# A change to a kernel

A Trainium2 kernel in Tile for eight cores. Each change is traced through the code before it is run; then its result is given, and at the end why.

## The inputs

From the reference program:

~~~python
kernel_name = 'mk_adj_resnorm_d1_adj_128_269211'
_drawn_inputs = setup_float32
def setup_float32(seed: int = 0):
    np.random.seed(seed)
    _w = jnp.asarray
    def _rec_inputs():
        import jax
        import jax.numpy as jnp
        _gk = jax.random.key(0)
        x = -9.806e-05 + 1 * jax.random.normal(jax.random.fold_in(_gk, 1), (8192, 128), jnp.float32)
        _a = jax.random.bernoulli(jax.random.fold_in(_gk, 2), 0.00390625, (8192, 8192))
        _a = jnp.logical_or(_a, jnp.eye(8192, dtype=bool))
        _af = _a.astype(jnp.float32)
        _af = _af * jax.random.uniform(jax.random.fold_in(_gk, 3), (8192, 8192), jnp.float32, 0.05, 1)
        adj = _af
        return x, adj
    x, adj = _rec_inputs()
    def _L0_gnn_setup():
        import jax, jax.numpy as jnp
        import numpy as np
        def _lap_mul(A, x):
            d = 1.0 / jnp.sqrt(jnp.sum(A, axis=-1))
            return d[:, None] * (A @ (d[:, None] * x))
        key = jax.random.key(0)
        k1, k2, k3, k4, k5, k6 = jax.random.split(key, 6)
        N, D_IN, D_OUT = (4096, 128, 128)
        x = jax.random.normal(k1, (N, D_IN), dtype=jnp.float32)
        A = jax.random.uniform(k2, (N, N), dtype=jnp.float32)
        s1 = 1.0 / np.sqrt(D_IN)
        W1 = jax.random.uniform(k3, (D_IN, D_OUT), minval=-s1, maxval=s1, dtype=jnp.float32)
        b1 = jax.random.uniform(k4, (D_OUT,), minval=-s1, maxval=s1, dtype=jnp.float32)
        W2 = jax.random.uniform(k5, (D_IN, D_OUT), minval=-s1, maxval=s1, dtype=jnp.float32)
        b2 = jax.random.uniform(k6, (D_OUT,), minval=-s1, maxval=s1, dtype=jnp.float32)
        return {'x': x, 'A': A, 'W1': W1, 'b1': b1, 'W2': W2, 'b2': b2, 'sigma': 1, 'k': 4}
    _L0_gnn_all = _L0_gnn_setup()
    _L0_gnn_in = {k: v for k, v in _L0_gnn_all.items() if k in ('W1', 'b1', 'W2', 'b2', )}
    del _L0_gnn_all
    return {
        "x": x,
        "adj": adj,
        "L0_gnn_W1": _L0_gnn_in["W1"],
        "L0_gnn_b1": _L0_gnn_in["b1"],
        "L0_gnn_W2": _L0_gnn_in["W2"],
        "L0_gnn_b2": _L0_gnn_in["b2"],
    }
def setup_float32(seed=0):
    import zlib
    import numpy as np
    out = dict(_drawn_inputs(seed))
    spreads = {}
    factors = {}
    for name, (base, spread) in spreads.items():
        noise = np.random.default_rng([zlib.crc32(name.encode()), seed]).standard_normal(out[name].shape)
        drawn = base * np.exp(spread * noise) if base else spread * noise
        out[name] = jnp.asarray(drawn.astype(out[name].dtype))
    for name, factor in factors.items():
        out[name] = (out[name] * factor).astype(out[name].dtype)
    return out
def setup_inputs():
    return {k: jnp.asarray(v).astype(jnp.bfloat16) for k, v in setup_float32(0).items()}
~~~

## The kernel

This version passes the check below. Lines that stand in the diff are not repeated here, as marked.

~~~python
import concourse.bass as bass
import concourse.tile as tile
from concourse import mybir
from concourse.masks import make_identity
F32 = mybir.dt.float32
BF16 = mybir.dt.bfloat16
FP16 = mybir.dt.float16
I32 = mybir.dt.int32
U32 = mybir.dt.uint32
U16 = mybir.dt.uint16
# ... lines 11 to 24 stand in the diff
        inc = cc.remote_dma_broadcast_einops(out, in_, remote_sem=recv, repeat=pattern)
        cc.wait_inc(recv, inc, acquire=[out])
def kernel(tc, ins, outs):
# ... lines 28 to 42 stand in the diff
        nc.vector.memset(ones_bf[:], 1.0)
        ones_f = cp.tile([128, 128], F32, name="ones_f")
        nc.vector.memset(ones_f[:], 1.0)
        neghalf = cp.tile([128, 128], F32, name="neghalf")
        nc.vector.memset(neghalf[:], -0.5)
        zero_bf = cp.tile([128, 512], BF16, name="zero_bf")
        nc.vector.memset(zero_bf[:], 0.0)
        ones_row = cp.tile([128, 128], BF16, name="ones_row")
# ... lines 51 to 279 stand in the diff
~~~

## The check

Each version is built for the chip and then run in the instruction-level simulator with its race detector on. The run must end, and the outputs must be finite and agree with the reference within bounds. A version can fail by a data race, a semaphore race, a deadlock, NaN or inf, wrong values, a read of memory that it has not written, or a refusal by the build. The simulator fills memory that was never written with NaN and refuses most reads of bytes that still belong to an earlier tile. Tile gives a tile its slot at its first write; tiles of one tag take their slots in the order in which the code first writes them, while other ready work may be reordered; a deadlock over slots is found when the kernel is built.

## Change 1, to the kernel above

~~~diff
--- before.py
+++ after.py
@@ -11,14 +11,15 @@
 ACTF = mybir.ActivationFunctionType
 OP = mybir.AluOpType
 AX = mybir.AxisListType
+ET = mybir.EngineType
 ALL8 = [list(range(8))]
 NT = 8
-NB = 64
+PE_SUM = (3, 6)
+KB = 1024
+A0, B0, C0, D0 = 0, 16 * KB, 32 * KB, 56 * KB
+DSIZE = 14 * KB
 def input_shard_spec():
-    return {
-        "adj": (("core_a", "core_b", "hbm"), None),
-        "x": (("core_a", "core_b", "hbm"), None),
-    }
+    return {"adj": (("core_a", "core_b", "hbm"), None)}
 def _allgather(tc, out, in_, pattern="R p f -> S p R f"):
     with tc.collective(replica_groups=ALL8, shared_outs=[out], sems=1) as cc:
         (recv,) = cc.sems
@@ -28,15 +29,32 @@
     nc = tc.nc
     adj, x = ins["adj"], ins["x"]
     out = outs[0]
-    adj_t = adj.rearrange("(p t) j -> t p j", t=NT)
-    out_v = out.rearrange("(r p t) d -> p r t d", r=8, p=128)
+    adj_v = adj.rearrange("(G c i q) (R g m) -> G c q g i R m", G=4, c=4, i=32, q=2, R=8, g=4, m=256)
+    out_v = out.rearrange("(r g c i q) d -> c g i r (q d)", r=8, g=4, c=4, i=32, q=2)
+    xt_v = x.rearrange("(r g c i q) d -> g c q i r d", r=8, g=4, c=4, i=32, q=2)
     with (
         tc.sbuf_pool(name="const", bufs=1) as cp,
+        tc.sbuf_pool(name="ov", bufs=1) as ov,
         tc.psum_pool(name="ps", bufs=1) as pp,
         tc.tile_pool(name="dram", bufs=1, space=bass.MemoryType.DRAM) as dp,
     ):
         nc.scalar.preload_act_table_set("natural_log_exp_and_others")
-        AT = cp.tile([128, NB, 1024], BF16, name="AT")
+        pid = nc.scalar.partition_id()
+        AT = cp.tile([128, 32, 1024], U32, name="AT")
+        ATb = AT[:].bitcast(BF16).rearrange("p b (i two) -> p b i two", two=2)
+        xown = cp.tile([128, NT, 128], BF16, name="xown")
+        xo = x[bass.ds(pid * 1024, 1024), :].rearrange("(g c i q) d -> g i c (q d)", g=4, c=4, i=32, q=2)
+        for g in range(4):
+            nc.scalar.dma_start(out=xown[32 * g:32 * g + 32].rearrange("p (c q) d -> p c (q d)", q=2), in_=xo[g])
+        W1 = cp.tile([128, 128], BF16, name="W1")
+        W2 = cp.tile([128, 128], BF16, name="W2")
+        b1c = cp.tile([128, 1], BF16, name="b1c")
+        b1f = cp.tile([128, 1], F32, name="b1f")
+        b2r = cp.tile([128, 128], BF16, name="b2r")
+        nc.scalar.dma_start(out=W1[:], in_=ins["L0_gnn_W1"][:, :])
+        nc.scalar.dma_start(out=W2[:], in_=ins["L0_gnn_W2"][:, :])
+        nc.scalar.dma_start(out=b1c[:], in_=ins["L0_gnn_b1"].rearrange("(p o) -> p o", o=1))
+        nc.scalar.dma_start(out=b2r[:], in_=ins["L0_gnn_b2"].rearrange("(o d) -> o d", o=1).to_broadcast([128, 128]))
         ident = cp.tile([128, 128], BF16, name="ident")
         make_identity(nc, ident[:])
         ones_bf = cp.tile([128, 1], BF16, name="ones_bf")
@@ -51,229 +69,287 @@
         nc.vector.memset(ones_row[:], 1.0)
         lnb = cp.tile([128, 1], F32, name="lnb")
         nc.vector.memset(lnb[:], 1e-5)
-        W1 = cp.tile([128, 128], BF16, name="W1")
-        W2 = cp.tile([128, 128], BF16, name="W2")
-        b1c = cp.tile([128, 1], BF16, name="b1c")
-        b1f = cp.tile([128, 1], F32, name="b1f")
-        b2r = cp.tile([128, 128], BF16, name="b2r")
-        xown = cp.tile([128, NT, 128], BF16, name="xown")
-        nc.scalar.dma_start(out=xown[:], in_=x.rearrange("(p t) d -> p t d", t=NT))
-        nc.scalar.dma_start(out=W1[:], in_=ins["L0_gnn_W1"][:, :])
-        nc.scalar.dma_start(out=W2[:], in_=ins["L0_gnn_W2"][:, :])
-        nc.scalar.dma_start(out=b1c[:], in_=ins["L0_gnn_b1"].rearrange("(p o) -> p o", o=1))
-        nc.scalar.dma_start(out=b2r[:], in_=ins["L0_gnn_b2"].rearrange("(o d) -> o d", o=1).to_broadcast([128, 128]))
-        nc.vector.tensor_copy(b1f[:], b1c[:])
+        io128i = cp.tile([128, 128], I32, name="io128i")
+        nc.gpsimd.iota(io128i[:], pattern=[[1, 128]], base=0, channel_multiplier=0)
+        io128 = cp.tile([128, 128], BF16, name="io128")
+        nc.gpsimd.tensor_copy(io128[:], io128i[:])
+        pi = cp.tile([128, 1], I32, name="pi")
+        nc.gpsimd.iota(pi[:], pattern=[[0, 1]], base=0, channel_multiplier=1)
+        pm = cp.tile([128, 1], I32, name="pm")
+        nc.vector.tensor_scalar(pm[:], pi[:], 31, None, op0=OP.bitwise_and)
+        pf = cp.tile([128, 1], F32, name="pf")
+        nc.vector.tensor_copy(pf[:], pm[:])
+        na1 = cp.tile([128, 1], F32, name="na1")
+        na2 = cp.tile([128, 1], F32, name="na2")
+        nc.vector.tensor_scalar(na1[:], pf[:], 1.0, -1.0, op0=OP.is_ge, op1=OP.mult)
+        nc.vector.tensor_scalar(na2[:], pf[:], 2.0, -1.0, op0=OP.is_ge, op1=OP.mult)
+        qb = cp.tile([128, 4, 8], I32, name="qb")
+        for q in range(4):
+            nc.gpsimd.iota(qb[:, q, :], pattern=[[0, 8]], base=(q % 2) * 4096 + 512 * (q // 2), channel_multiplier=0)
         rsum = cp.tile([128, NT], F32, name="rsum")
         zT = cp.tile([128, 1024], BF16, name="zT")
         nbias = cp.tile([128, NT], F32, name="nbias")
+        eps = cp.tile([128, NT], F32, name="eps")
         d2v = cp.tile([128, NT], F32, name="d2v")
+        idx = cp.tile([128, NT, 4], U32, name="idx")
+        Sall = cp.tile([128, NT, 4], F32, name="Sall")
         acc = pp.tile([128, 1024], F32, name="acc")
+        def wk(name):
+            return pp.tile([128, 1024], F32, name=name, tag="wk", bufs=3)
         def zero_acc(a):
             for h in range(2):
                 nc.tensor.matmul(a[:, h * 512:(h + 1) * 512], ones_row[:], zero_bf[:], start=True, stop=False)
         def inv_sqrt(dst, src, bias=0.0):
             nc.scalar.activation(dst, src, ACTF.Ln, bias=bias)
             nc.scalar.activation(dst, dst, ACTF.Exp, scale=-0.5)
-        with (
-            tc.sbuf_pool(name="p1", bufs=1) as p1,
-            tc.sbuf_pool(name="stgp", bufs=8) as stgp,
-            tc.sbuf_pool(name="junkp", bufs=2) as jp,
-        ):
-            dbc = p1.tile([128, 1024], F32, name="dbc")
-            y1 = [p1.tile([128, 8, 128], BF16, name=f"y1_{t}") for t in range(NT)]
+        def a_block(R, s, u, v):
+            return ATb[:, R * 4 + s // 2, u:v, s % 2]
+        zall = [ov.tile([128, 8, 512], BF16, name=f"zall{h}", offset=A0 + 8 * KB * h) for h in range(2)]
+        y1 = [ov.tile([128, 8, 128], BF16, name=f"y1_{t}", offset=B0 + 2 * KB * t) for t in range(NT)]
+        sel = ov.tile([128, 4, 128], F32, name="sel", offset=D0 + 6 * KB)
+        dbc = [ov.tile([128, 512], F32, name=f"dbc{h}", offset=D0 + 2 * KB * h) for h in range(2)]
+        hT = ov.tile([128, 1024], BF16, name="hT", offset=D0 + 4 * KB)
+        nc.gpsimd.memset(sel[:], 0.0)
+        for G in range(4):
+            nc.vector.tensor_scalar(sel[:, G, G * 32:(G + 1) * 32], io128[:, 0:32], pf[:], None, op0=OP.is_equal)
+        def product1(piece, u, v, last=False):
+            for r in range(8):
+                nc.tensor.matmul(acc[:, u:v], y1[piece][:, r, :], a_block(r, piece, u, v), start=False, stop=last and r == 7)
+        def prod_cols(piece, n):
+            product1(piece, 0, min(n * 128, 512))
+            if n > 4:
+                product1(piece, 512, n * 128)
+        with tc.manual_schedule(engines={ET.PE, ET.Activation, ET.DVE}):
             zero_acc(acc)
-            def product(piece, i0, i1, last):
-                for r in range(8):
-                    for c0 in range(i0 * 128, i1 * 128, 512):
-                        c0e = c0
-                        c1 = min(c0 + 512, i1 * 128)
-                        if c0 // 512 != (c1 - 1) // 512:
-                            mid = (c0 // 512 + 1) * 512
-                            rngs = [(c0, mid), (mid, c1)]
-                        else:
-                            rngs = [(c0, c1)]
-                        for (u, v) in rngs:
-                            nc.tensor.matmul(acc[:, u:v], y1[piece][:, r, :], AT[:, r * 8 + piece, u:v],
-                                             start=False, stop=last and r == 7)
+            junk = ov.tile([128, 2048], BF16, name="junk", offset=A0 + 8 * KB)
+            dgs = [None] * NT
+            def dbc_mm(t):
+                dps = wk("dps")
+                nc.tensor.matmul(dps[:, :128], ones_f[:], dgs[t][:], start=True, stop=True)
+                nc.scalar.activation(dbc[t // 4][:, (t % 4) * 128:(t % 4 + 1) * 128], dps[:, :128], ACTF.Copy)
             for t in range(NT):
-                rs = p1.tile([128, 4], F32, name=f"rs{t}")
-                rps = pp.tile([128, 512], F32, name="rps", tag="misc", bufs=1)
-                for c in range(4):
-                    stg = stgp.tile([128, 2048], BF16, name="stg")
-                    nc.sync.dma_start(out=stg[:], in_=adj_t[t, :, c * 2048:(c + 1) * 2048])
-                    tp = pp.tile([128, 16, 128], BF16, name="tp", tag="wk", bufs=2)
-                    sv = stg[:].rearrange("p (r q t) -> p r t q", r=2, t=NT)
-                    for b in range(16):
-                        nc.tensor.transpose(tp[:, b, :], sv[:, b // 8, b % 8, :], ident[:])
-                    nc.vector.tensor_copy(AT[:, c * 16:(c + 1) * 16, t * 128:(t + 1) * 128], tp[:])
-                    if c < 3:
-                        junk = jp.tile([128, 2048], BF16, name="junk")
-                        nc.scalar.activation(junk[:], stg[:], ACTF.Copy, accum_out=rs[:, c:c + 1])
-                    else:
-                        for b in range(16):
-                            nc.tensor.matmul(rps[:, 0:1], AT[:, c * 16 + b, t * 128:(t + 1) * 128], ones_bf[:],
-                                             start=(b == 0), stop=(b == 15))
-                r1 = p1.tile([128, 1], F32, name=f"r1_{t}")
-                nc.vector.tensor_scalar(r1[:], rps[:, 0:1], rs[:, 0:1], rs[:, 1:2], op0=OP.add, op1=OP.add)
-                nc.vector.tensor_add(rsum[:, t:t + 1], r1[:], rs[:, 2:3])
-                dt_ = p1.tile([128, 1], F32, name=f"d_{t}")
-                inv_sqrt(dt_[:], rsum[:, t:t + 1])
-                ysrc = p1.tile([128, 128], BF16, name=f"ysrc{t}")
-                nc.vector.tensor_scalar(ysrc[:], xown[:, t, :], dt_[:], None, op0=OP.mult)
+                part = ov.tile([128, 4], F32, name=f"part{t}", offset=D0 + 8 * KB + 32 * t)
+                for G in range(4):
+                    n = t * 4 + G
+                    stg = ov.tile([128, 2048], BF16, name=f"stg{n}", offset=C0 + 4 * KB * (n % 6))
+                    for g in range(4):
+                        nc.sync.dma_start(out=stg[32 * g:32 * g + 32, :].rearrange("p (r m) -> p r m", r=8),
+                                          in_=adj_v[G, t // 2, t % 2, g])
+                    i0 = t * 128 + G * 32
+                    nc.vector.transpose(AT[:, :, i0:i0 + 32], stg[:].bitcast(U32).rearrange("p (c i) -> p c i", i=32))
+                    if t not in PE_SUM:
+                        nc.scalar.activation(junk[:], stg[:], ACTF.Copy, accum_out=part[:, G:G + 1])
+                for pc in range(t - 1):
+                    product1(pc, t * 128, (t + 1) * 128)
+                rp = wk("rp")
+                if t in PE_SUM:
+                    for b in range(64):
+                        nc.tensor.matmul(rp[:, 0:1], ATb[:, b // 2, t * 128:(t + 1) * 128, b % 2], ones_bf[:],
+                                         start=(b == 0), stop=(b == 63))
+                else:
+                    for G in range(4):
+                        nc.tensor.matmul(rp[:, 0:1], sel[:, G, :], part[:, G:G + 1], start=(G == 0), stop=(G == 3))
+                dt_ = ov.tile([128, 1], F32, name=f"d_{t}", offset=D0 + 8 * KB + 512 + 32 * t)
+                inv_sqrt(dt_[:], rp[:, 0:1])
+                ysrc = ov.tile([128, 128], BF16, name=f"ysrc{t}", offset=D0 + 9 * KB + 256 * (t % 2))
+                nc.scalar.activation(ysrc[:], xown[:, t, :], ACTF.Copy, scale=dt_[:])
                 _allgather(tc, y1[t][:], ysrc[:])
-                dg = p1.tile([128, 128], F32, name=f"dg{t % 2}")
-                nc.vector.tensor_scalar(dg[:], ident[:], dt_[:], None, op0=OP.mult)
-                dps = pp.tile([128, 512], F32, name="dps", tag="misc", bufs=1)
-                nc.tensor.matmul(dps[:, :128], ones_f[:], dg[:], start=True, stop=True)
-                nc.scalar.activation(dbc[:, t * 128:(t + 1) * 128], dps[:, :128], ACTF.Copy)
+                nc.scalar.activation(rsum[:, t:t + 1], rp[:, 0:1], ACTF.Copy)
+                dgs[t] = ov.tile([128, 128], F32, name=f"dg{t}", offset=D0 + 10 * KB + 512 * (t % 3))
+                nc.gpsimd.tensor_scalar(dgs[t][:], ident[:], dt_[:], None, op0=OP.mult)
                 if t > 0:
-                    product(t - 1, 0, t, False)
-                    for pc in range(t):
-                        product(pc, t, t + 1, False)
-            product(NT - 1, 0, NT, True)
-            hT = p1.tile([128, 1024], BF16, name="hT")
+                    dbc_mm(t - 1)
+                    prod_cols(t - 1, t + 1)
+            dbc_mm(NT - 1)
+            for h in range(2):
+                product1(NT - 1, h * 512, (h + 1) * 512, last=True)
+            b1f_done = nc.vector.tensor_copy(b1f[:], b1c[:])
+            augall = [ov.tile([128, 8, 512], BF16, name=f"augall{h}", offset=B0 + 8 * KB * h) for h in range(2)]
             for h in range(2):
                 sl = slice(h * 512, (h + 1) * 512)
-                nc.vector.tensor_mul(hT[:, sl], acc[:, sl], dbc[:, sl])
-                zp = pp.tile([128, 512], F32, name="zp", tag="wk", bufs=2)
-                nc.tensor.matmul(zp[:], W1[:], hT[:, sl], start=True, stop=True)
-                zl = p1.tile([128, 512], F32, name=f"zl{h}")
-                nc.scalar.activation(zl[:], zp[:], ACTF.Identity, bias=b1f[:])
+                nc.vector.tensor_mul(hT[:, sl], acc[:, sl], dbc[h][:])
+                zp = wk("zp")
+                nc.tensor.matmul(zp[:, :512], W1[:], hT[:, sl], start=True, stop=True)
+                zl = ov.tile([128, 512], F32, name=f"zl{h}", offset=D0 + 6 * KB + 2 * KB * h)
+                nc.scalar.activation(zl[:], zp[:, :512], ACTF.Identity, bias=b1f[:])
                 nc.vector.scalar_tensor_tensor(zT[:, sl], zl[:], 0.1, zl[:], op0=OP.mult, op1=OP.max)
-        with (
-            tc.sbuf_pool(name="p2", bufs=1) as p2,
-            tc.sbuf_pool(name="p2b", bufs=2) as p2b,
-        ):
-            kpool = tc.sbuf_pool(name="kpool", bufs=1)
-            p3 = kpool.__enter__()
-            zall = [p3.tile([128, 8, 512], BF16, name=f"zall{h}") for h in range(2)]
-            augall = [p3.tile([128, 8, 512], BF16, name=f"augall{h}") for h in range(2)]
-            pi = p2.tile([128, 1], I32, name="pi")
-            nc.gpsimd.iota(pi[:], pattern=[[0, 1]], base=0, channel_multiplier=1)
-            pm = p2.tile([128, 1], I32, name="pm")
-            nc.vector.tensor_scalar(pm[:], pi[:], 31, None, op0=OP.bitwise_and)
-            pf = p2.tile([128, 1], F32, name="pf")
-            nc.vector.tensor_copy(pf[:], pm[:])
-            na1 = p2.tile([128, 1], F32, name="na1")
-            na2 = p2.tile([128, 1], F32, name="na2")
-            nc.vector.tensor_scalar(na1[:], pf[:], 1.0, -1.0, op0=OP.is_ge, op1=OP.mult)
-            nc.vector.tensor_scalar(na2[:], pf[:], 2.0, -1.0, op0=OP.is_ge, op1=OP.mult)
-            for h in range(2):
-                sl = slice(h * 512, (h + 1) * 512)
                 _allgather(tc, zall[h][:], zT[:, sl])
-                zsq = p2b.tile([128, 512], F32, name="zsq", bufs=1)
-                nc.vector.tensor_mul(zsq[:], zT[:, sl], zT[:, sl])
-                sp = pp.tile([128, 512], F32, name="sp", tag="wk", bufs=2)
-                nc.tensor.matmul(sp[:], neghalf[:], zsq[:], start=True, stop=True)
-                hi = p2b.tile([128, 512], BF16, name="hi", bufs=1)
-                nc.vector.tensor_copy(hi[:], sp[:])
-                u = p2b.tile([128, 512], F32, name="u", bufs=1)
-                nc.vector.scalar_tensor_tensor(u[:], hi[:], na1[:], sp[:], op0=OP.mult, op1=OP.add)
-                mid = p2b.tile([128, 512], BF16, name="mid", bufs=1)
+                zsq = ov.tile([128, 512], F32, name=f"zsq{h}", offset=D0 + 2 * KB * h)
+                nc.scalar.activation(zsq[:], zT[:, sl], ACTF.Square)
+                sp = wk("sp")
+                nc.tensor.matmul(sp[:, :512], neghalf[:], zsq[:], start=True, stop=True)
+                for k in range(4):
+                    nc.tensor.matmul(sp[:, 512 + k:513 + k], zsq[:, k * 128:(k + 1) * 128], ones_f[:, 0:1], start=True, stop=True)
+                hi = ov.tile([128, 512], BF16, name=f"hi{h}", offset=D0 + 10 * KB)
+                nc.scalar.activation(hi[:], sp[:, :512], ACTF.Copy)
+                u = ov.tile([128, 512], F32, name=f"u{h}", offset=D0 + 6 * KB + 2 * KB * h)
+                nc.vector.scalar_tensor_tensor(u[:], hi[:], na1[:], sp[:, :512], op0=OP.mult, op1=OP.add)
+                mid = ov.tile([128, 512], BF16, name=f"mid{h}", offset=D0 + 11 * KB)
                 nc.vector.tensor_copy(mid[:], u[:])
-                aug = p2b.tile([128, 512], BF16, name="aug")
+                aug = ov.tile([128, 512], BF16, name=f"aug{h}", offset=D0 + 12 * KB + KB * h)
                 nc.vector.scalar_tensor_tensor(aug[:], mid[:], na2[:], u[:], op0=OP.mult, op1=OP.add)
                 for g in range(4):
                     _allgather(tc, augall[h][32 * g:32 * g + 3], aug[32 * g:32 * g + 3, :])
-                bp = pp.tile([128, 512], F32, name="bp", tag="misc", bufs=1)
-                for k in range(4):
-                    nc.tensor.matmul(bp[:, k:k + 1], zsq[:, k * 128:(k + 1) * 128], ones_f[:, 0:1], start=True, stop=True)
-                nc.vector.tensor_scalar(nbias[:, 4 * h:4 * h + 4], bp[:, 0:4], -(1.0 + 2.0 ** -19), -(2.0 ** -13), op0=OP.mult, op1=OP.add)
-                if h == 0:
-                    eps = p2.tile([128, NT], F32, name="eps")
-                nc.vector.tensor_scalar(eps[:, 4 * h:4 * h + 4], bp[:, 0:4], -(2.0 ** -19), -(2.0 ** -13) + 1e-10, op0=OP.mult, op1=OP.add)
-            keys = [p3.tile([128, 2048], F32, name=f"key{q}") for q in range(3)]
+                nc.vector.tensor_scalar(nbias[:, 4 * h:4 * h + 4], sp[:, 512:516], -(1.0 + 2.0 ** -19), -(2.0 ** -13), op0=OP.mult, op1=OP.add)
+                nc.vector.tensor_scalar(eps[:, 4 * h:4 * h + 4], sp[:, 512:516], -(2.0 ** -19), -(2.0 ** -13) + 1e-10, op0=OP.mult, op1=OP.add)
+            keys = [ov.tile([128, 2048], F32, name=f"key{q}", offset=C0 + 8 * KB * q) for q in range(3)]
             for q in range(3):
-                nc.gpsimd.iota(keys[q][:].bitcast(I32), pattern=[[1024, 4], [1, 4], [8, 128]], base=0, channel_multiplier=0)
-            qb = p2.tile([128, 4, 8], I32, name="qb")
-            nc.gpsimd.iota(qb[:], pattern=[[0, 4], [0, 8]], base=0, channel_multiplier=0)
-            for q in range(1, 4):
-                nc.gpsimd.iota(qb[:, q, :], pattern=[[0, 8]], base=(q % 2) * 4096 + 4 * (q // 2), channel_multiplier=0)
+                nc.gpsimd.iota(keys[q][:].bitcast(I32), pattern=[[1024, 4], [1, 512]], base=0, channel_multiplier=0)
+            xtab = dp.tile([8, 8, 128, 128], BF16, name="xtab")
+            xtf = xtab[:].rearrange("r s p d -> (r s p) d")
+            for c in range(4):
+                for q in range(2):
+                    for g in range(4):
+                        nc.sync.dma_start(out=xtab[:, 2 * c + q, 32 * g:32 * g + 32, :].rearrange("r p d -> p r d"),
+                                          in_=xt_v[g, c, q])
             acc2 = pp.tile([128, 1024], F32, name="acc")
             zero_acc(acc2)
-            y2tab = dp.tile([8, 128, NT, 128], BF16, name="y2tab")
-            idx = p2.tile([128, NT, 4], U32, name="idx")
-            Sall = p2.tile([128, NT, 4], F32, name="Sall")
-            xb = p2.tile([128, NT, 128], BF16, name="xb")
-            kc = 0
-            for t in range(NT):
-                cand = p2b.tile([128, 32], F32, name="cand")
-                lhs = zT[:, t * 128:(t + 1) * 128]
-                for q in range(4):
-                    h = q // 2
-                    key = keys[kc % 3]
-                    kc += 1
-                    kv = key[:].bitcast(FP16).rearrange("p (n two) -> p n two", two=2)
-                    kps = [pp.tile([128, 2, 512], F32, name="kp", tag="wk", bufs=2) for _ in range(2)]
-                    for s in range(4):
-                        R = (q % 2) * 4 + s
-                        nc.tensor.matmul(kps[s // 2][:, s % 2, :], lhs, zall[h][:, R, :], start=True, stop=False)
-                    for s in range(4):
-                        R = (q % 2) * 4 + s
-                        nc.tensor.matmul(kps[s // 2][:, s % 2, :], ones_row[32 * s:32 * s + 3, :],
-                                         augall[h][32 * s:32 * s + 3, R, :], start=False, stop=True)
-                    for m in range(2):
-                        nc.scalar.activation(kv[:, m * 1024:(m + 1) * 1024, 1], kps[m][:].rearrange("p a b -> p (a b)"),
-                                             ACTF.Identity, scale=2.0, bias=nbias[:, t:t + 1])
-                    nc.vector.max(out=cand[:, q * 8:(q + 1) * 8], in_=key[:])
+            y2 = [None] * NT
+            xg = [[None] * 4 for _ in range(NT)]
+            dead = AT[:, 0:32:4, :].bitcast(BF16)
+            afb = [None] * NT
+            def product2(n, last=False):
+                s, k = n // 4, n % 4
+                for r in (2 * k, 2 * k + 1):
+                    for hh in range(2):
+                        nc.tensor.matmul(acc2[:, hh * 512:(hh + 1) * 512], y2[s][:, r, :],
+                                         a_block(r, s, hh * 512, (hh + 1) * 512), start=False, stop=False)
+            def small(t, cand):
+                o = D0 + 13 * KB
                 nc.vector.tensor_tensor(cand[:].bitcast(I32), cand[:].bitcast(I32), qb[:].rearrange("p a b -> p (a b)"), op=OP.bitwise_or)
-                top = p2b.tile([128, 8], F32, name="top")
+                top = ov.tile([128, 8], F32, name=f"top{t}", offset=o + 256 + 32 * (t % 2))
                 nc.vector.max(out=top[:], in_=cand[:])
                 tv = top[:].bitcast(U16).rearrange("p (n two) -> p n two", two=2)
                 tk = top[:].bitcast(FP16).rearrange("p (n two) -> p n two", two=2)
-                nc.vector.tensor_copy(idx[:, t, :], tv[:, 0:4, 0])
-                dd = p2b.tile([128, 4], F32, name="dd")
+                dd = ov.tile([128, 4], F32, name=f"dd{t}", offset=o + 320 + 32 * (t % 2))
                 nc.vector.tensor_scalar(dd[:], tk[:, 0:4, 1], -1.0, eps[:, t:t + 1], op0=OP.mult, op1=OP.add)
                 nc.vector.tensor_scalar(dd[:], dd[:], 1e-10, 131072.0, op0=OP.max, op1=OP.min)
+                nc.vector.tensor_copy(idx[:, t, :], tv[:, 0:4, 0])
+                ab = ov.tile([128, 2, 4], I32, name=f"ab{t}", offset=o + 448 + 32 * (t % 2))
+                nc.vector.tensor_scalar(ab[:, 0, :], idx[:, t, :].bitcast(I32), 127, None, op0=OP.bitwise_and)
+                nc.vector.tensor_scalar(ab[:, 1, :], idx[:, t, :].bitcast(I32), 7, None, op0=OP.logical_shift_right)
+                afb[t] = ov.tile([128, 2, 4], F32, name=f"afb{t}", offset=o + 512 + 32 * t)
+                nc.gpsimd.tensor_copy(afb[t][:], ab[:])
+                return dd
+            def chain(t, dd):
+                o = D0 + 13 * KB
                 nc.scalar.activation(dd[:], dd[:], ACTF.Ln)
                 nc.scalar.activation(dd[:], dd[:], ACTF.Exp, scale=0.5)
-                S = Sall[:, t, :]
-                ssum = p2b.tile([128, 1], F32, name="ssum")
-                nc.scalar.activation(S, dd[:], ACTF.Exp, scale=-0.5, accum_out=ssum[:])
+                ssum = ov.tile([128, 1], F32, name=f"ssum{t}", offset=o + 384 + 32 * (t % 2))
+                nc.scalar.activation(Sall[:, t, :], dd[:], ACTF.Exp, scale=-0.5, accum_out=ssum[:])
                 nc.scalar.activation(d2v[:, t:t + 1], rsum[:, t:t + 1], ACTF.Ln, bias=ssum[:])
                 nc.scalar.activation(d2v[:, t:t + 1], d2v[:, t:t + 1], ACTF.Exp, scale=-0.5)
-                ysrc = p2b.tile([128, 128], BF16, name="ysrc")
-                nc.vector.tensor_scalar(ysrc[:], xown[:, t, :], d2v[:, t:t + 1], None, op0=OP.mult)
-                y2 = p2b.tile([128, 8, 128], BF16, name="y2")
-                _allgather(tc, y2[:], ysrc[:])
-                nc.sync.dma_start(out=y2tab[:].rearrange("r p t d -> p r t d")[:, :, t, :], in_=y2[:])
-                for r in range(8):
-                    for hh in range(2):
-                        nc.tensor.matmul(acc2[:, hh * 512:(hh + 1) * 512], y2[:, r, :], AT[:, r * 8 + t, hh * 512:(hh + 1) * 512],
-                                         start=False, stop=False)
+                if t == NT - 1:
+                    d2b = cp.tile([128, NT], BF16, name="d2b")
+                    nc.scalar.activation(d2b[:], d2v[:], ACTF.Copy)
+                    _allgather(tc, D[:], d2b[:])
+                ysrc = ov.tile([128, 128], BF16, name=f"ysrc2{t}", offset=D0 + 12 * KB + 256 * (t % 2))
+                nc.scalar.activation(ysrc[:], xown[:, t, :], ACTF.Copy, scale=d2v[:, t:t + 1])
+                y2[t] = ov.tile([128, 8, 128], BF16, name=f"y2_{t}", offset=D0 + 2 * KB * (t % 2))
+                _allgather(tc, y2[t][:], ysrc[:])
+                for k in range(4):
+                    xg[t][k] = ov.tile([128, 128], BF16, name=f"xg{t}{k}", offset=D0 + 4 * KB + 256 * (t * 4 + k))
+                    nc.gpsimd.indirect_dma_start(out=xg[t][k][:], out_offset=None, in_=xtf,
+                                                 in_offset=bass.IndirectOffsetOnAxis(ap=idx[:, t, k:k + 1], axis=0))
+            def onehots(t):
+                oa = dead[:, 3, (t % 4) * 512:(t % 4) * 512 + 512].rearrange("p (k a) -> p k a", a=128)
+                ob = dead[:, 2, t * 256:t * 256 + 256].rearrange("p (k b) -> p k b", b=64)
+                for k in range(4):
+                    nc.gpsimd.tensor_scalar(oa[:, k, :], io128[:], afb[t][:, 0, k:k + 1], None, op0=OP.is_equal)
+                    nc.gpsimd.tensor_scalar(ob[:, k, :], io128[:, 0:64], afb[t][:, 1, k:k + 1], Sall[:, t, k:k + 1],
+                                            op0=OP.is_equal, op1=OP.mult)
+            def ohaT(t):
+                return dead[:, t // 4, (t % 4) * 512:(t % 4) * 512 + 512]
+            def onehot_t(t):
+                oa = dead[:, 3, (t % 4) * 512:(t % 4) * 512 + 512]
+                tp = wk("tp")
+                tb = tp[:].bitcast(BF16)
+                for k in range(4):
+                    nc.tensor.transpose(tb[:, k * 128:(k + 1) * 128], oa[:, k * 128:(k + 1) * 128], ident[:])
+                nc.scalar.activation(ohaT(t), tb[:, 0:512], ACTF.Copy)
+            D = cp.tile([128, 8, NT], BF16, name="D")
+            OH_BUILD = {16: (0, 1), 20: (2, 3), 24: (4, 5), 28: (6,)}
+            OH_T = {18: 0, 19: 1, 22: 2, 23: 3, 26: 4, 27: 5, 30: 6}
+            pend = {}
+            LAG = 8
+            for n in range(32):
+                t, q = n // 4, n % 4
+                if q == 0:
+                    cand = ov.tile([128, 32], F32, name=f"cand{t}", offset=D0 + 13 * KB + 128 * (t % 2))
+                h = q // 2
+                key = keys[n % 3]
+                kv = key[:].bitcast(FP16).rearrange("p (n two) -> p n two", two=2)
+                lhs = zT[:, t * 128:(t + 1) * 128]
+                kps = [wk("kp") for _ in range(2)]
+                for s in range(4):
+                    R = (q % 2) * 4 + s
+                    nc.tensor.matmul(kps[s // 2][:, (s % 2) * 512:(s % 2) * 512 + 512], lhs, zall[h][:, R, :], start=True, stop=False)
+                for s in range(4):
+                    R = (q % 2) * 4 + s
+                    nc.tensor.matmul(kps[s // 2][:, (s % 2) * 512:(s % 2) * 512 + 512], ones_row[32 * s:32 * s + 3, :],
+                                     augall[h][32 * s:32 * s + 3, R, :], start=False, stop=True)
+                if n >= LAG:
+                    product2(n - LAG)
+                for m in range(2):
+                    nc.scalar.activation(kv[:, m * 1024:(m + 1) * 1024, 1], kps[m][:],
+                                         ACTF.Identity, scale=2.0, bias=nbias[:, t:t + 1])
+                nc.vector.max(out=cand[:, q * 8:(q + 1) * 8], in_=key[:])
+                if q == 1 and t > 0:
+                    chain(t - 1, pend.pop(t - 1))
+                for tt in OH_BUILD.get(n, ()):
+                    onehots(tt)
+                if n in OH_T:
+                    onehot_t(OH_T[n])
+                if q == 3:
+                    pend[t] = small(t, cand)
+            chain(NT - 1, pend.pop(NT - 1))
+            onehots(NT - 1)
+            for n in range(32 - LAG, 32 - LAG + 4):
+                product2(n)
+            onehot_t(NT - 1)
+            xb = ov.tile([128, NT, 128], BF16, name="xb", offset=B0)
+            for t in range(NT):
                 nc.gpsimd.tensor_add(xb[:, t, :], xown[:, t, :], b2r[:])
-            kpool.__exit__(None, None, None)
-            opool = tc.sbuf_pool(name="opool", bufs=2)
-            p4 = opool.__enter__()
-            tabf = y2tab[:].rearrange("r p t d -> (r p t) d")
+            w = ov.tile([128, 32], F32, name="w", offset=B0 + 2 * KB)
+            for hf in range(2):
+                gp = wk("gp")
+                for n in range(16):
+                    t, k = 4 * hf + n // 4, n % 4
+                    nc.tensor.matmul(gp[:, n * 64:(n + 1) * 64], ohaT(t)[:, k * 128:(k + 1) * 128],
+                                     D[:].rearrange("p r s -> p (r s)"), start=True, stop=True)
+                tmp = ov.tile([128, 16, 64], F32, name=f"tmp{hf}", offset=A0 + 4 * KB * hf)
+                nc.vector.tensor_mul(tmp[:].rearrange("p n b -> p (n b)"), gp[:], dead[:, 2, hf * 1024:(hf + 1) * 1024])
+                nc.vector.reduce_sum(w[:, 16 * hf:16 * hf + 16], tmp[:], axis=AX.X)
+            for n in range(28, 32):
+                product2(n)
+            h2 = ov.tile([128, 1024], BF16, name="h2", offset=B0 + 3 * KB)
             for t in range(NT):
                 for k in range(4):
-                    xg = p4.tile([128, 128], BF16, name="xg", bufs=4)
-                    nc.gpsimd.indirect_dma_start(out=xg[:], out_offset=None, in_=tabf,
-                                                 in_offset=bass.IndirectOffsetOnAxis(ap=idx[:, t, k:k + 1], axis=0))
-                    dS = p4.tile([128, 128], BF16, name="dS", bufs=4)
-                    nc.vector.tensor_scalar(dS[:], ident[:], Sall[:, t, k:k + 1], None, op0=OP.mult)
-                    nc.tensor.matmul(acc2[:, t * 128:(t + 1) * 128], xg[:], dS[:],
+                    n = 4 * t + k
+                    dS = ov.tile([128, 128], BF16, name=f"dS{n}", offset=A0 + 8 * KB + 256 * n)
+                    nc.vector.tensor_scalar(dS[:], ident[:], w[:, n:n + 1], None, op0=OP.mult)
+                    nc.tensor.matmul(acc2[:, t * 128:(t + 1) * 128], xg[t][k][:], dS[:],
                                      start=False, stop=(k == 3 and t % 4 == 3))
-            h2 = p4.tile([128, 1024], BF16, name="h2")
-            for hh in range(2):
-                nc.vector.tensor_copy(h2[:, hh * 512:(hh + 1) * 512], acc2[:, hh * 512:(hh + 1) * 512])
             for g in range(4):
-                og = p4.tile([128, 2, 128], BF16, name="og")
+                sl = slice(g * 256, g * 256 + 256)
+                nc.scalar.activation(h2[:, sl], acc2[:, sl], ACTF.Copy)
+            for g in range(4):
+                og = ov.tile([128, 2, 128], BF16, name=f"og{g}", offset=B0 + 5 * KB + 512 * g)
+                mv = ov.tile([128, 2, 2], F32, name=f"mv{g}", offset=B0 + 7 * KB + 32 * g)
+                rstd = ov.tile([128, 2], F32, name=f"rstd{g}", offset=B0 + 7 * KB + 256 + 32 * g)
+                op_ = wk("op")
+                rr = [ov.tile([128, 128], F32, name=f"rr{g}{s}", offset=B0 + 8 * KB + 512 * (2 * g + s)) for s in range(2)]
                 for s in range(2):
                     t = 2 * g + s
-                    op_ = pp.tile([128, 512], F32, name="op", tag="wk", bufs=2)
-                    nc.tensor.matmul(op_[:, :128], h2[:, t * 128:(t + 1) * 128], W2[:], start=True, stop=True)
-                    rr = p4.tile([128, 128], F32, name="rr")
-                    nc.vector.scalar_tensor_tensor(rr[:], op_[:, :128], d2v[:, t:t + 1], xb[:, t, :], op0=OP.mult, op1=OP.add)
-                    st = p4.tile([128, 6], F32, name="st")
-                    nc.vector.bn_stats(st[:], rr[:])
-                    mv = p4.tile([128, 2], F32, name="mv")
-                    nc.vector.bn_aggr(mv[:], st[:])
-                    rstd = p4.tile([128, 1], F32, name="rstd")
-                    inv_sqrt(rstd[:], mv[:, 1:2], bias=lnb[:])
-                    nc.vector.tensor_scalar(og[:, s, :], rr[:], mv[:, 0:1], rstd[:], op0=OP.subtract, op1=OP.mult)
-                oall = p4.tile([128, 8, 256], BF16, name="oall")
+                    nc.tensor.matmul(op_[:, s * 128:s * 128 + 128], h2[:, t * 128:(t + 1) * 128], W2[:], start=True, stop=True)
+                    nc.vector.scalar_tensor_tensor(rr[s][:], op_[:, s * 128:s * 128 + 128], d2v[:, t:t + 1], xb[:, t, :], op0=OP.mult, op1=OP.add)
+                    st = ov.tile([128, 6], F32, name=f"st{t}", offset=B0 + 7 * KB + 512 + 32 * t)
+                    nc.vector.bn_stats(st[:], rr[s][:])
+                    nc.vector.bn_aggr(mv[:, s, :], st[:])
+                inv_sqrt(rstd[:], mv[:, :, 1], bias=lnb[:])
+                for s in range(2):
+                    nc.vector.tensor_scalar(og[:, s, :], rr[s][:], mv[:, s, 0:1], rstd[:, s:s + 1], op0=OP.subtract, op1=OP.mult)
+                oall = ov.tile([128, 8, 256], BF16, name=f"oall{g}", offset=C0 + 4 * KB * g)
                 _allgather(tc, oall[:], og[:].rearrange("p a b -> p (a b)"))
-                nc.sync.dma_start(out=out_v[:, :, 2 * g:2 * g + 2, :], in_=oall[:].rearrange("p r (a b) -> p r a b", a=2))
-            opool.__exit__(None, None, None)
+                for gg in range(4):
+                    nc.sync.dma_start(out=out_v[g, gg], in_=oall[32 * gg:32 * gg + 32])
~~~

### Trace

1. Hunks in order.
   - Header: `x` loses its shard spec, so every core holds all 8192 rows. Offsets `A0` to `D0` and `PE_SUM` are new.
   - Setup: `AT` becomes U32 [128,32,1024]. `xown` is loaded by `partition_id`. The `ov` pool places tiles by byte offset.
   - Constants: `io128`, `pf`, `qb`, `idx`, `Sall`. PSUM has `acc` and tag `wk` with 3 slots of 4 KiB.
   - Phase 1: DVE 32×32 transposes into `AT`, row sums by `sel` or PE, `product1`, all under `manual_schedule`.
   - Middle: `zl`, `zsq`, `hi`, `u`, `mid`, `aug`, gathered into `zall` and `augall`.
   - Phase 2: 32 trips with `small`, `chain`, `onehots`, `onehot_t`, lagged `product2`; `dead` reuses parts of `AT`.
   - Tail: `w` from one-hots, `dS`, normalisation, output DMAs.

2. Does it fit? `AT` is 131072 bytes. `ov` ends at D0 + 14 KiB = 71680. For `cp`: xown 2048, zT 2048, W1/W2/b2r/ident 1024, ones_f and neghalf 1024, zero_bf 1024, ones_row 256, io128i 512, io128 256, qb/idx/Sall/D 512, rsum/nbias/eps/d2v 128; about twelve small tiles at 32 bytes are 384. That is 9216. The total is 211968, against about 208 KiB = 212992 usable. PSUM: `acc` 2 banks, `wk` 6 banks, 8 in all. Both fit, with about 0.9 KiB spare in SBUF.

3. Do rows and columns line up? `adj_v[G, t//2, t%2, g]` gives row G·256 + c·64 + 2i + q with t = 2c + q, and `i0 = t * 128 + G * 32`. `xown` uses partition 32g + i and slot 2c + q, the same order. In columns, a U32 pair holds q, and 128 pairs give blocks c of 32, so block R·4 + c puts (g, i) on the partitions. `a_block` reads `R * 4 + s // 2` and `s % 2`, which matches.

4. Is `product1` complete? At t=1 the inner loop is empty and `prod_cols(0, 2)` covers columns 0–255. At t=4, pieces 0–2 take columns 512–639, then piece 3 takes 0–639 as two ranges. At t=7, pieces 0–5 take the last 128, and piece 6 takes 0–1023. Piece 7 follows with `last=True`. Every piece meets every column once.

5. Do offset tiles overlap while alive? `zsq{h}` covers `dbc[h]` after `tensor_mul(hT...)`. `zl0` covers `sel`, last read at t=7. `zl1` covers `part`, `d_` and `ysrc`, whose readers are traced earlier. `cand` covers `aug1`, and `ysrc2` covers `aug0`, both already gathered. `xg` runs from D0+4 KiB to D0+12 KiB over `hT`, `u`, `hi`, `mid`, all finished. `zall1` covers `junk`, whose last use is in phase 1.

6. Can `y2` be overwritten early? `chain(t)` runs at trip 4t+5. `product2` reads `y2[t]` at trips 4t+8 to 4t+11. `chain(t+2)`, on the same bytes, is at 4t+13. For t=5 the last read is trip 31 and `chain(7)` follows the loop. The bytes are free in time.

7. Is `dead` really dead? It is blocks 0, 4, 8 and so on, so s = 0 and 1 only. `product2(0..7)` runs at trips 8 to 15, and the first `onehots` is at trip 16. Later products read s ≥ 2, in other blocks. `oa` reuses `(t % 4) * 512`: tile 4 is built at trip 24, and `onehot_t(0)` ran at 18. Tile 7 comes after the loop, `onehot_t(3)` at 23. No conflict arises.

8. Who writes the operands of `onehots(tt)`? It reads `afb[tt]` and `Sall[:, tt, k:k + 1]`. `afb[tt]` comes from `small(tt)` at trip 4tt+3: tile 1 at 7, tile 3 at 15, tile 5 at 23, tile 6 at 27. Builds are at 16, 20, 24 and 28, so `afb` is always present.

9. `Sall[:, t, :]` has one writer, `nc.scalar.activation(Sall[:, t, :], dd[:], ACTF.Exp, ...)` in `chain(t)`. The call is `if q == 1 and t > 0: chain(t - 1, ...)`, so `chain(tt)` is at trip 4(tt+1)+1 = 4tt+5.
   - Trip 16, tiles 0 and 1: chains at 5 and 9, written.
   - Trip 20, tiles 2 and 3: chains at 13 and 17, written.
   - Trip 24, tiles 4 and 5: chains at 21 and 25. Tile 5 is one trip late.
   - Trip 28, tile 6: chain at 29, also one trip late.
   - Tile 7: `chain(NT - 1)` precedes `onehots(NT - 1)`, written.

10. Could dependency tracking repair the order? Dependencies follow the order in which accesses are traced. The read at trip 24 precedes the write at trip 25, so it gives a write-after-read edge: the activation is held behind the Pool instruction. No schedule can swap them. Does another line fill `Sall`? Its only other mention is `Sall = cp.tile(...)`, with no memset. It sits in `cp`, the first pool opened, under its own name and with no offset, so its bytes have no earlier owner.

11. The effect: `tensor_scalar(ob[:, k, :], io128[:, 0:64], ..., Sall[:, 5, k], op1=OP.mult)` takes a scalar that nothing has written. The fill is NaN, and 0·NaN is NaN, so all 64 entries of `ob` would be NaN, then `w`, `dS` and `acc2`. The read itself is the first wrong event.

12. Remaining places. Table indices: `qb` gives (q%2)·4096 + 512·(q//2), and keys add 1024·s + m, so index & 127 is the partition and >> 7 is R·8 + s, as in `xtab` and `D`. The tail tiles in B0 and A0 replace `augall` and `zall` after their last matmuls. `out_v[g, gg]` is [32, 8, 256] against `oall`. The body of `_allgather` is only partly printed and is not judged.

13. Weighing: nothing earlier in the code was found to fail. The reads of `Sall` tiles 5 and 6 before `chain(5)` and `chain(6)` are certain on every schedule. The forecast is a read of never-written memory at trip 24; the NaN fill makes a NaN report the nearest alternative.

Verdict before the run: it reads memory that it has not written, or goes out of bounds (chance of passing: 4 in 100).

### Result

The version read memory that it had not written, or went out of bounds.

~~~text
concourse.bass_interp.WorkerFailure: Worker process crashed during simulation: 1 (exit code 1), 2 (exit code 1), 3 (exit code 1), 5 (exit code 1), 6 (exit code 1), 8 (exit code 1)
Worker 1 raised RuntimeError: Attempt to read data for sbuf tensor Sall_165 (id: 34) accessed memory that's uninitialized
(The other workers' errors are in this exception's `raised`, and on stderr.)
~~~

## Trying a fix

Step 9 found this fault. The message names `Sall_165`, the tile whose slices for 5 and 6 `onehots` reads at trips 24 and 28, before `chain(5)` and `chain(6)`. The repair must build each after its chain, still ahead of `OH_T`; the trip table alone sets this.

~~~diff
--- before.py
+++ after.py
@@ -269,5 +269,5 @@
                 nc.scalar.activation(ohaT(t), tb[:, 0:512], ACTF.Copy)
             D = cp.tile([128, 8, NT], BF16, name="D")
-            OH_BUILD = {16: (0, 1), 20: (2, 3), 24: (4, 5), 28: (6,)}
+            OH_BUILD = {16: (0, 1), 20: (2, 3), 24: (4,), 25: (5,), 29: (6,)}
             OH_T = {18: 0, 19: 1, 22: 2, 23: 3, 26: 4, 27: 5, 30: 6}
             pend = {}
~~~

Within a trip `chain` is traced before `onehots`, so trips 25 and 29 read slices 5 and 6 after their writes. The transposes at trips 27 and 30 still follow the builds, and the reused `oa` slots were transposed by trips 19 and 22. No space changes. PE now waits on Pool, which waits on Activation, without a cycle. The tail has not been simulated yet, so a hidden race or wrong values there is the main risk. Chance of passing: 82 in 100.

The patched version passed the check.

The pass confirms that both reads now follow their writes and shows no second fault; the patched version was not run on a chip. It cures the fault and keeps the change, giving up one trip between build and transpose for tiles 5 and 6. "the trip table alone sets this" is false: `if q == 1 and t > 0:` sets the trip of each chain, and moving that call is another place to mend.

## Why change 1 failed

The rule that decides the case is that dependencies follow the order in which the code traces the accesses: in fully unrolled code, as here, Tile never makes a read traced before its only write wait for it. It comes from the code's order together with the message. Before the change, `Sall` was read only in the tail, after the loop had written every slice.

A chip would be harmed too: by the code, Pool would scale two tiles' one-hots by leftover bytes, spoiling `w` and the output (not run).

The trace in hindsight. The forecast was right, by the true cause. Step 9 decided it by comparing 4tt+5 with the build trips; step 10 ruled out both a reorder and another writer. One count is off: step 2 has "about twelve small tiles at 32 bytes are 384", but the printed one-column tiles and `d2b` in `cp` number ten, 320 bytes, so the total is 211904, which still fits. The result settles the NaN-or-unwritten-read doubt of step 13: the read itself was refused. Step 12 is also wrong that the body of `_allgather` is only partly printed: its first three lines stand in the diff and its last two in the kernel listing, and the change touches none of them.

To carry over. When a software-pipelined loop takes its trip numbers from a hand-written table, compute for every entry, the later ones included, the trip that writes each operand; here `afb` was ready at 4t+3 but `Sall` only at 4t+5.
